# A change to a kernel

A Trainium2 kernel in raw Bass. Each change is traced through the code before it is run; then its result is given, and at the end why.

## The inputs

From the reference program:

~~~python
kernel_name = 'mk_xattn_ffn_d1_seqx_r8_d8a6bd'
~~~

The reference program's inputs, by name, type and shape:

~~~text
x: float32 [4, 512, 128]
ctx_1024: float32 [4, 154, 128]
mask_SxS2_ik0: int32 [512, 154]
L0_xattn_Wq: float32 [128, 128]
L0_xattn_bq: float32 [128]
L0_xattn_Wk: float32 [128, 128]
L0_xattn_bk: float32 [128]
L0_xattn_Wv: float32 [128, 128]
L0_xattn_bv: float32 [128]
L0_xattn_Wo: float32 [128, 128]
L0_xattn_bo: float32 [128]
L0_ffn_Wg: float32 [128, 16]
L0_ffn_W1: float32 [16, 128, 256]
L0_ffn_b1: float32 [16, 256]
L0_ffn_W11: float32 [16, 128, 256]
L0_ffn_b11: float32 [16, 256]
L0_ffn_W2: float32 [16, 256, 128]
L0_ffn_b2: float32 [16, 128]
L0_ffn_Ws1: float32 [128, 512]
L0_ffn_bs1: float32 [512]
L0_ffn_Ws11: float32 [128, 512]
L0_ffn_bs11: float32 [512]
L0_ffn_Ws2: float32 [512, 128]
L0_ffn_bs2: float32 [128]
~~~

## The kernel

This version passes the check below. Parts that the changes do not touch are left out, as marked.

~~~python
from contextlib import ExitStack
import concourse.bass as bass
from concourse import mybir
ALU = mybir.AluOpType
ACT = mybir.ActivationFunctionType
AX = mybir.AxisListType
F32 = mybir.dt.float32
F32R = mybir.dt.float32r
BF16 = mybir.dt.bfloat16
I32 = mybir.dt.int32
U32 = mybir.dt.uint32
P = 128
B, S, D = 4, 512, 128
NH, DK = 16, 8
SK = 154
SKP = 160
NG, HG = 4, 4
NE, H = 16, 256
NX = 18
NT = B * S // P
QT = S // P
TOK = B * S
EPS = 1e-5
MASKED = -float(2 ** 100)
BIG = 1e30
TILES = 2 * TOK // P + NE
# ... lines 27 to 29 left out
FILL = 8
XW = D + 2
NB = 3 * NE
C_ID = 0
C_MQ = 128
C_MK = 129
C_SELM = 130
C_SELO = 134
C_EPS = 138
C_DESC = 139
C_UP = 155
C_T128 = 283
C_TILE = C_T128 + NE
C_SPARE = C_TILE + TILES
C_DEST = C_SPARE + TILES
C_QUAD = C_DEST + 2 * NT
C_PART = C_QUAD + HG
C_WHO = C_PART + 3
C_ROW = C_WHO + 1
C_FIRST = C_ROW + 1
C_LAST = C_FIRST + 1
C_END = C_LAST + 32
V_BQ, V_BK, V_B1, V_B11 = 0, 4, 8, 12
V_END = 16
CW = SKP + P
# ... lines 55 to 62 left out
        self.eng, self.sem, self.base, self.i, self.per, self.k = eng, sem, 0, 0, 0, 0
# ... lines 64 to 72 left out
def reach(eng, sem, i, per, k):
    if isinstance(i, int) and i * per + k <= 0:
        return
    eng.wait_ge(sem, i * per + k)
# ... lines 77 to 82 left out
def build(nc, x, ctx_t, wq, wk, wv, wo, mask_q, mask_k, bias_cols, bv_rows, bo_rows, bs_rows, wg,
          b_rows, w_shared, w_up, w_down, consts, out):
    stack = ExitStack()
    with stack:
        def sb(name, shape, dt=F32):
            return stack.enter_context(nc.sbuf_tensor(name, shape, dt))
        def sem(name):
            return stack.enter_context(nc.semaphore(name))
        slot_dram = nc.dram_tensor("slot_rows", (SLOTS, XW), F32, kind="Internal").ap()
        result_dram = nc.dram_tensor("result_rows", (SLOTS + 2 * TOK, D), F32, kind="Internal").ap()
        cst = sb("cst", [P, C_END])
        vec = sb("vec", [P, V_END])
        xs = sb("xs", [P, NT, D])
        x_hi, x_lo = sb("x_hi", [P, TOK], F32R), sb("x_lo", [P, TOK], F32R)
        bn, mv = sb("bn", [P, NT, 6]), sb("mv", [P, NT, 2])
        std, rstd, nmr = sb("std", [P, NT]), sb("rstd", [P, NT]), sb("nmr", [P, NT])
        xr = [sb(f"xr{k}", [P, NT, XW]) for k in range(2)]
# ... lines 100 to 102 left out
        cum, nb, thr = (sb(n, [P, B + 1, NE]) for n in ("cum", "nb", "thr"))
        end, delta, q_new, q_jump = (sb(n, [P, B, NE]) for n in ("end", "delta", "q_new", "q_jump"))
        q_last, q_step = sb("q_last", [P, B + 1, NE]), sb("q_step", [P, NE])
        rank, piece = sb("rank", [P, QT, NE]), sb("piece", [P, QT, NE])
        scr, past = sb("scr", [P, NE, NE]), sb("past", [P, B, NE])
        te_part, te_one, te_col = sb("te_part", [P, B]), sb("te_one", [P, B + 1]), sb("te_col", [P, 1])
        slot_f, slot = sb("slot_f", [P, 2, NT]), sb("slot", [P, 2, NT], U32)
        on_t = sb("on_t", [P, S])
        xn_b = on_t[:, :].rearrange("p (q d) -> p q d", q=QT)
        zero = sb("zero", [P, FILL * XW])
        bsr = sb("bsr", [NB, D])
        wg_s, wg_hl = sb("wg_s", [P, NE]), sb("wg_hl", [P, 2 * NE], F32R)
        w_raw = sb("w_raw", [P, 2, WE])
        up_b, one_b = sb("up_b", [P, P], BF16), sb("one_b", [P, P], BF16)
        w = sb("w", [P, 2, 2, 2 * H], F32R)
        wd = sb("wd", [P, NE, 2 * D])
        wr = sb("wr", [P, NE, WU])
        b_raw = sb("b_raw", [NB, D])
        b_part, b_sel = (sb(n, [NB, D], BF16) for n in ("b_part", "b_sel"))
        b_all = sb("b_all", [P, D], BF16)
        attention = ExitStack()
# ... lines 124 to 129 stand in the diff
        wq_hi, wq_lo = sa("wq_hi", [P, NG * P], F32R), sa("wq_lo", [P, NG * P], F32R)
        wk_hi, wk_lo = sa("wk_hi", [P, NG * P], F32R), sa("wk_lo", [P, NG * P], F32R)
        wv_hi, wv_lo = sa("wv_hi", [P, D], F32R), sa("wv_lo", [P, D], F32R)
# ... lines 133 to 154 stand in the diff
        on = sa("on", [P, QT, D])
        attention.close()
# ... lines 157 to 163 left out
        yo = sb("yo", [P, 4, D])
        xo = sb("xo", [P, NT, 2, D])
# ... lines 166 to 172 stand in the diff
         xn_done, xt_done, xhi_done, xlo_done, ctx_hi_done, ctx_split, k_mm,
         k_part_done, k_stack_done, ks_done, ksl_done, v_mm, v_done, rinv_done, vx_done, vl_done, q_mm,
         q_part_done, qs_done, smax_mm, max_done, mt_mm, qmax_done, st_mm, exp_done, pv_mm, os_done, ot_mm,
# ... lines 176 to 182 stand in the diff
            "k_stack_done ks_done ksl_done v_mm v_done rinv_done vx_done vl_done q_mm q_part_done qs_done smax_mm "
# ... lines 184 to 190 stand in the diff
        ld_r = [sem(f"ld_r{c}") for c in range(B)]
        returned = [sem(f"returned{r}") for r in range(4)]
        ident = cst[:, C_ID:C_ID + P]
        def up_weights(n):
            e = block_of(n)
            return wr[:, e, :] if e < NE else wu[:, rung(n) % RW, :]
# ... lines 197 to 218 stand in the diff
            def load_rows(g):
                if g >= 2:
                    sp.wait_ge(tx_mm, g - 1)
                    sp.wait_ge(meta_done, g - 1)
                sp.dma_start(xg[:, g % 2, :, :], rows[GROUPS[g]]).then_inc(ld_g[g % 2], 16)
            ring = [n for n in range(RUN) if block_of(n) >= NE]
            def load_weights(d):
                n = block_of(ring[d])
                e = sp.value_load(te[0:1, n:n + 1], min_val=0, max_val=NE - 1)
                if d >= RW:
                    sp.wait_ge(eh_done, 2 * (ring[d - RW] + 1))
                sp.dma_start(wu[:, d % RW, :], w_up[bass.ds(e, 1), :, :].rearrange("a p n -> (a p) n")
                             ).then_inc(ld_u[d % RW], 16)
            sp.wait_ge(tile_known, 1)
            for d in range(RW):
                load_weights(d)
            sp.wait_ge(sent, 2 * NT * 16)
# ... lines 236 to 244 left out
            for r in range(4):
                sp.wait_ge(returned[r], (RUN - r + 3) // 4 * 16)
            pairs = result_dram[SLOTS:SLOTS + 2 * TOK, :].rearrange("(p t k) d -> p t k d", t=NT, k=2)
            for c in range(B):
                sp.dma_start(xo[:, QT * c:QT * c + QT, :, :], pairs[:, QT * c:QT * c + QT, :, :]).then_inc(ld_r[c], 16)
            for c in range(B):
                sp.wait_ge(out_done, c + 1)
                sp.dma_start(out[:, QT * c:QT * c + QT, :], xs[:, QT * c:QT * c + QT, :]).then_inc(stored, 16)
            sp.wait_ge(zeroed, 16)
            sp.wait_ge(stored, 16 * B)
        @block.vector
        def _(dve):
            chain = Chain(dve, dve_step)
            link = chain.then
            def statistics(tiles, rows):
# ... lines 260 to 278 stand in the diff
                return xs[:, bass.ds((b + nb) * QT + q, 1), :].rearrange("p a d -> p (a d)")
            def batch_statistics(b, nb):
                reach(dve, x1_done, b, 1, nb + 1)
                statistics(range(QT), (batch_rows(b, nb, q) for q in range(QT))).then_inc(ln_step, 1)
                reach(dve, ln_step, b, 3, 3 * nb + 1)
                for q in range(QT):
# ... lines 285 to 291 stand in the diff
                                         op0=ALU.mult, op1=ALU.mult).then_inc(ln_step, 1)
                reach(dve, ln_step, b, 3, 3 * nb + 3)
                reach(dve, turned_lo, b, 1, nb)
                reach(dve, copied, b, 1, nb)
                for q in range(QT):
                    last = dve.tensor_scalar(xn_b[:, q, :], batch_rows(b, nb, q), rstd[:, q:q + 1], nmr[:, q:q + 1],
                                             ALU.mult, ALU.add)
                last.then_inc(normed, 1)
            def batch_low(b, nb):
                reach(dve, turned_hi, b, 1, nb + 1)
                tok = bass.ds((b + nb) * S, S)
                dve.tensor_tensor(x_lo[:, tok], ps[:, T_, :], x_hi[:, tok].bitcast(F32), ALU.subtract).then_inc(turned_lo, 1)
# ... lines 304 to 308 left out
            def largest(b, of, m, one):
                tiles = slice(QT * b, QT * b + QT)
                link(dve.tensor_reduce(four(m, b), of[:, tiles, :], AX.X, ALU.max))
                link(dve.tensor_tensor(one[:, tiles, :], of[:, tiles, :], four_rows(m, b), ALU.is_equal))
            def first_of_largest(b, one):
                tiles = slice(QT * b, QT * b + QT)
# ... lines 315 to 317 left out
            def read_logits(b):
                tiles = slice(QT * b, QT * b + QT)
# ... lines 320 to 323 left out
            def pick(b, step):
                tiles = slice(QT * b, QT * b + QT)
# ... lines 326 to 339 left out
            def gates(b):
# ... lines 341 to 343 left out
                tiles = slice(QT * b, QT * b + QT)
# ... lines 345 to 348 left out
            def slots(b, step):
                tiles = slice(QT * b, QT * b + QT)
# ... lines 351 to 374 left out
                else:
# ... lines 376 to 378 left out
                    dve.tensor_copy(slot[:, :, tiles], slot_f[:, :, tiles]).then_inc(slots_done, 1)
            def next_blocks(b):
# ... lines 381 to 383 left out
                link(dve.tensor_tensor(q_last[:, b + 1, :], q_last[:, b, :], q_step[:, :], ALU.add))
            def tile_experts():
                link(dve.tensor_scalar(past[:, :, :], end[:, :, :], cst[:, C_ROW:C_ROW + 1], None, ALU.is_le))
                link(dve.tensor_reduce(te_part[:, :], past[:, :, :], AX.X, ALU.add))
                link(dve.scalar_tensor_tensor(out=te_one[:, 0:B], in0=past[:, :, NE - 1], scalar=-float(NE), in1=te_part[:, :],
                                              op0=ALU.mult, op1=ALU.add))
# ... lines 390 to 442 stand in the diff
                                                in1=bor[:, :].unsqueeze(1).to_broadcast([P, B, D]),
                                                op0=ALU.add, op1=ALU.add)
            def key_stack(b, m):
                reach(dve, k_part_done, b, 4, m + 1)
                reach(dve, ks_done, b, 16, 4 * m - 4)
                dve.scalar_tensor_tensor(out=k_stack[:, m % 2, :], in0=ps[:, Q_, 0:SKP],
                                         scalar=vec[:, V_BK + m % 4:V_BK + m % 4 + 1], in1=k_part[:, m % 2, :].bitcast(F32),
                                         op0=ALU.add, op1=ALU.subtract).then_inc(k_stack_done, 1)
            def q_stack(b, m):
                reach(dve, q_part_done, b, 4, m + 1)
                reach(dve, st_mm, b, 20, 5 * m + 5 - 20)
                dve.scalar_tensor_tensor(out=qs[:, m % 4, :], in0=ps[:, Q_, :],
                                         scalar=vec[:, V_BQ + m % 4:V_BQ + m % 4 + 1], in1=q_part[:, m % 2, :].bitcast(F32),
                                         op0=ALU.add, op1=ALU.subtract).then_inc(qs_done, 1)
            def row_max(b, m, q):
                for a in range(2):
                    reach(dve, smax_mm, b, 32, 8 * m + 2 * q + a + 1)
                    dve.tensor_reduce(mpad[:, m % 2, q, 96 + 2 * a:98 + 2 * a],
                                      ps[:, KS_ + a, 0:2 * SK].rearrange("p (c k) -> p c k", c=2),
                                      AX.X, ALU.max, negate=True).then_inc(max_done, 1)
# ... lines 463 to 478 left out
            def add_attention(b, nb):
                reach(dve, x1_mm, b, 1, nb + 1)
                tiles = bass.ds((b + nb) * QT, QT)
                dve.tensor_tensor(xs[:, tiles, :], ps[:, T_, :].rearrange("p (q d) -> p q d", q=QT), xs[:, tiles, :],
                                  ALU.add).then_inc(x1_done, 1)
            def bias_step(k):
# ... lines 485 to 494 left out
                else:
                    ins = dve.tensor_tensor(b_raw[:, :], b_raw[:, :], b_part[:, :], ALU.subtract)
                ins.then_inc(b_step, 1)
            def batch(b):
                last = b == B - 1
                for g in range(NG):
# ... lines 501 to 508 stand in the diff
                        gates(b - 2)
                    if g == 1 and b >= 2:
# ... lines 511 to 514 left out
                        key_stack(b, g + 2)
                    if g == 3 and b:
# ... lines 517 to 522 stand in the diff
                        next_blocks(b - 2)
                    if g == 3 and b:
# ... lines 525 to 530 stand in the diff
                        add_attention(b, -1)
                        batch_statistics(b, -1)
# ... lines 533 to 549 left out
                    if b == 0 and g in (1, 2):
                        if g == 1:
                            dve.wait_ge(ld_b, 32)
# ... lines 553 to 575 stand in the diff
            def linear_half(k):
                u = k % 4
# ... lines 578 to 581 left out
                dve.scalar_tensor_tensor(out=f_h[:, k % RF, :], in0=ps[:, AB_ + 2 * (k % 2) + 1, :],
                                         scalar=vec[:, V_B11 + u:V_B11 + u + 1], in1=f_s[:, k % 2, :],
                                         op0=ALU.add, op1=ALU.mult).then_inc(h_done, 1)
            def add_shared(c):
                dve.wait_ge(w2_mm, 2 * c + 2)
                rows = xs[:, QT * c:QT * c + QT, :]
                dve.tensor_tensor(rows, ps[:, SUM_[c % 2], :].rearrange("p (q d) -> p q d", q=QT), rows,
                                  ALU.add).then_inc(x2_done, 1)
# ... lines 590 to 631 left out
            def meta(g):
                dve.wait_ge(ld_g[g % 2], 16 * (g // 2) + 16)
                cols = slice(4 * g, 4 * g + 4)
# ... lines 635 to 638 left out
            def hidden(n):
# ... lines 640 to 642 left out
                for c in range(2):
                    dve.wait_ge(esilu_done, 2 * n + c + 1)
                    cols = slice(P * c, P * c + P)
# ... lines 646 to 669 left out
        def _(pool):
            def key_stacks(b, m):
                reach(pool, k_stack_done, b, 4, m + 1)
                reach(pool, st_mm, b, 20, 5 * m + 5 - 20)
                for j in range(HG):
                    pool.tensor_scalar(ks[:, HG * (m % 4) + j, :], k_stack[:, m % 2, :],
                                       cst[:, C_SELM + j:C_SELM + j + 1],
                                       cst[:, C_SELO + j:C_SELO + j + 1], ALU.mult, ALU.add).then_inc(ks_done, 1)
                reach(pool, ks_done, b, 16, 4 * m + 4)
                pool.tensor_tensor(ksl[:, m % 4, :, :], ks[:, HG * (m % 4):HG * (m % 4) + HG, P:SKP].bitcast(F32),
                                   cst[:, C_LAST:C_LAST + 32].unsqueeze(1).to_broadcast([P, HG, 32]),
                                   ALU.add).then_inc(ksl_done, 1)
            def context_low(b):
                pool.wait_ge(ctx_hi_done, b + 1)
                pool.tensor_tensor(c_lo[:, :], ctx_s[:, b, :], c_hi[:, :].bitcast(F32), ALU.subtract).then_inc(ctx_split, 1)
            def values(b, m):
                reach(pool, v_done, b, 1, m // 4 + 1)
                reach(pool, pv_mm, b, 20, 5 * m + 5 - 20)
                cols = slice(32 * (m % 4), 32 * (m % 4) + 32)
                pool.tensor_copy(vx[:, HG * (m % 4):HG * (m % 4) + HG, 0:DK],
                                 v_all[:, 0, cols].rearrange("p (h d) -> p h d", d=DK)).then_inc(vx_done, 1)
                pool.tensor_tensor(vl[:, m % 4, :, 0:DK],
                                   v_all[:, 1, cols].rearrange("p (j d) -> p j d", d=DK),
                                   cst[:, C_QUAD:C_QUAD + HG].unsqueeze(2).to_broadcast([P, HG, DK]),
                                   ALU.mult).then_inc(vl_done, 1)
            def split_weights(e):
                pool.wait_ge(ld_f[e], 16)
                pool.tensor_copy(w[:, e, 0, :], w_raw[:, e, 0:2 * H]).then_inc(w_split, 1)
                pool.wait_ge(w_split, 2 * e + 1)
                pool.tensor_tensor(w[:, e, 1, :], w_raw[:, e, 0:2 * H], w[:, e, 0, :].bitcast(F32), ALU.subtract).then_inc(w_split, 1)
            def send(c, pairs):
                pool.wait_ge(slots_done, c + 1)
                pool.wait_ge(copied, c + 1)
                for i in pairs:
                    t, k = QT * c + i // 2, i % 2
                    pool.indirect_dma_start(out=slot_dram[:, :],
                                            out_offset=bass.IndirectOffsetOnAxis(ap=slot[:, k, t:t + 1], axis=0),
                                            in_=xr[k][:, t, :], in_offset=None).then_inc(sent, 16)
            def batch(b):
                last = b == B - 1
                for g in range(NG):
                    if not last or g + 2 < NG:
                        key_stacks(b, g + 2)
                    if not last or g + 1 < NG:
                        values(b, g + 1)
                    if g == 1 and b < B - 1:
                        context_low(b + 1)
                    if g and b >= 2:
# ... lines 718 to 731 stand in the diff
            send(B - 1, range(2 * QT))
            for n in range(RUN):
                pool.wait_ge(yo_done, n + 1)
                pool.indirect_dma_start(out=result_dram[:, :],
                                        out_offset=bass.IndirectOffsetOnAxis(ap=dest[:, n:n + 1], axis=0),
# ... lines 737 to 747 stand in the diff
            def copy_rows(b, nb):
                for k in range(2):
                    last = act.activation(xr[k][:, bass.ds((b + nb) * QT, QT), 0:D], xn_b[:, :, :], ACT.Copy)
                last.then_inc(copied, 1)
            def gate_exp(b):
                act.wait_ge(ex_in, b + 1)
# ... lines 754 to 769 stand in the diff
                reach(act, k_stack_done, b, 4, m - 1)
                act.activation(k_part[:, m % 2, :], ps[:, Q_, 0:SKP], ACT.Identity, bias=mbk[:, m % 4:m % 4 + 1],
                               scale=cst[:, C_MK:C_MK + 1]).then_inc(k_part_done, 1)
            def q_hi(b, m):
                reach(act, q_mm, b, 4, m + 1)
                reach(act, qs_done, b, 4, m - 1)
                act.activation(q_part[:, m % 2, :], ps[:, Q_, :], ACT.Identity, bias=mbq[:, m % 4:m % 4 + 1],
                               scale=cst[:, C_MQ:C_MQ + 1]).then_inc(q_part_done, 1)
            def q_max_rows(b, m):
                reach(act, mt_mm, b, 4, m + 1)
                act.activation(qs[96:128, m % 4, :], ps[96:128, M_, :], ACT.Copy).then_inc(qmax_done, 1)
            def exponent(b, g, t):
# ... lines 782 to 784 left out
                act.activation(pf[:, n % RP, :], ps[:, ST_ + n % 2, :], ACT.Exp, scale=DK ** -0.5).then_inc(exp_done, 1)
# ... lines 786 to 790 left out
            def outputs(b, g):
                reach(act, pv_mm, b, 20, 5 * g + 5)
                reach(act, ot_mm, b, 4, g)
                act.activation(o_s[:, :], ps[:, O_, :], ACT.Copy).then_inc(os_done, 1)
            def turned_outputs(b, nb):
                reach(act, ont_mm, b, 1, nb + 1)
                reach(act, x1_mm, b, 1, nb)
                act.activation(on_t[:, :], ps[:, T_, :], ACT.Copy).then_inc(ont_done, 1)
            def batch(b):
                last = b == B - 1
                for g in range(NG):
# ... lines 802 to 809 left out
                        outputs(b, g - 1)
                    if g == 1 and b:
# ... lines 812 to 818 stand in the diff
                    if next2:
                        q_hi(b, g + 2)
# ... lines 821 to 826 stand in the diff
                        copy_rows(b, -1)
# ... lines 828 to 838 stand in the diff
            for b in range(B):
                batch(b)
            def silu(k):
# ... lines 842 to 844 left out
                act.activation(f_s[:, k % 2, :], ps[:, AB_ + 2 * (k % 2), :], ACT.Silu,
                               bias=vec[:, V_B1 + u:V_B1 + u + 1]).then_inc(silu_done, 1)
# ... lines 847 to 862 left out
            def x_group(g):
                act.wait_ge(tx_mm, g + 1)
                if g >= 2:
                    act.wait_ge(lin_mm, 4 * (g - 1))
                act.activation(x_t[:, g % 2, :], ps[:, TX_ + g % 2, :], ACT.Copy).then_inc(xgt_done, 1)
            def silu_tile(n):
                act.wait_ge(gate_mm, n + 1)
                for c in range(2):
                    if n >= 2:
                        act.wait_ge(eh_done, 2 * (n - 2) + c + 1)
                    cols = slice(P * c, P * c + P)
                    act.activation(e_s[:, n % 2, cols], ps[:, A_ + n % 2, cols], ACT.Silu,
                                   bias=up_weights(n)[:, 2 * H + c:2 * H + c + 1]).then_inc(esilu_done, 1)
# ... lines 876 to 881 left out
        def _(pe):
            def split_mm(out_ap, w_hi_ap, w_lo_ap, m_hi_ap, m_lo_ap, start=True, stop=True):
                pe.matmul(out_ap, w_hi_ap, m_hi_ap, start=start, stop=False)
                pe.matmul(out_ap, w_hi_ap, m_lo_ap, start=False, stop=False)
# ... lines 886 to 896 stand in the diff
                w = slice(P * (m % 4), P * (m % 4) + P)
# ... lines 898 to 903 stand in the diff
            def values(b, nb):
                reach(pe, qmax_done, b, 4, 4 * nb)
                reach(pe, lg_done, b, 1, nb - 1)
                for a, w in enumerate((slice(0, P), slice(SKP, SKP + P))):
                    last = split_mm(ps[:, M_, D * a:D * a + D], c_hi[:, w], c_lo[:, w], wv_hi[:, :], wv_lo[:, :])
                last.then_inc(v_mm, 1)
# ... lines 910 to 930 left out
            def scores(b, m, t):
# ... lines 932 to 941 left out
                pe.matmul(o, lhs, qs[:, g, :], start=t == 0, stop=True).then_inc(st_mm, 1)
# ... lines 943 to 956 left out
            def turn_out(b, m):
                reach(pe, os_done, b, 4, m + 1)
                reach(pe, on_done, b, 4, m)
                if m % 4 == 0:
# ... lines 961 to 966 stand in the diff
            def turn_normed(b, nb):
                reach(pe, normed, b, 1, nb + 1)
                if nb:
                    reach(pe, on_done, b, 4, 1)
                for q in range(QT):
                    last = pe.transpose(ps[:, T_, P * q:P * q + P], xn_b[:, q, :], ident)
# ... lines 973 to 1009 left out
            def batch(b):
                last = b == B - 1
                for g in range(NG):
                    next1, next2 = not last or g + 1 < NG, not last or g + 2 < NG
                    scores(b, g, 2)
                    if next2:
                        keys(b, g + 2)
# ... lines 1017 to 1020 left out
                    if g == 3 and not last:
# ... lines 1022 to 1027 stand in the diff
                    if g == 1 and b:
                        project(b, -1)
# ... lines 1030 to 1047 left out
                        weighted(b, g, t)
                    if next2:
# ... lines 1050 to 1071 stand in the diff
            for b in range(B):
                batch(b)
            def first(k):
# ... lines 1075 to 1077 left out
                for m, done in ((0, a_mm), (1, b_mm)):
                    cols = slice(H * m + P * u, H * m + P * u + P)
                    split_mm(ps[:, AB_ + 2 * (k % 2) + m, :], w[:, e, 0, cols], w[:, e, 1, cols], x_hi[:, tok],
                             x_lo[:, tok]).then_inc(done, 1)
# ... lines 1082 to 1135 left out
            def up(n):
                g = n // 4
                weights, d = up_weights(n), rung(n)
# ... lines 1139 to 1210 left out
def kernel(x, ctx_1024, mask_SxS2_ik0, L0_xattn_Wq, L0_xattn_bq, L0_xattn_Wk, L0_xattn_bk, L0_xattn_Wv, L0_xattn_bv,
# ... lines 1212 to 1222 left out
    ctx_t = np.zeros((D, B, CW), np.float32)
# ... lines 1224 to 1233 left out
    arrays = {
# ... lines 1235 to 1243 left out
        "bv_rows": np.tile(np.asarray(L0_xattn_bv), (P, 1)),
        "bo_rows": np.tile(np.asarray(L0_xattn_bo), (P, 1)),
# ... lines 1246 to 1261 left out
~~~

## The check

Each version is built for the chip and then run in the instruction-level simulator with its race detector on. The run must end, and the outputs must be finite and agree with the reference within bounds. A version can fail by a data race, a semaphore race, a deadlock, NaN or inf, wrong values, a read of memory that it has not written, or a refusal by the build. The simulator fills memory that was never written with NaN and refuses most reads of bytes that still belong to an earlier tile.

## Change 1, to the kernel above

~~~diff
--- before.py
+++ after.py
@@ -124,6 +124,7 @@
         def sa(name, shape, dt=F32):
             return attention.enter_context(nc.sbuf_tensor(name, shape, dt))
         bor, row_nan = sa("bor", [P, D]), sa("row_nan", [P, QT])
+        row_any, row_inv = sa("row_any", [P, QT]), sa("row_inv", [P, QT])
         wo_s, bvr, ctx_s = sa("wo_s", [P, D]), sa("bvr", [P, D]), sa("ctx_s", [P, B, CW])
         identb = sa("identb", [P, P], BF16)
         mq_b, mk_b = sa("mq_b", [P, QT, SK], BF16), sa("mk_b", [P, S], BF16)
@@ -133,22 +134,17 @@
         mbq, mbk = sa("mbq", [P, NG]), sa("mbk", [P, NG])
         mpad = sa("mpad", [P, 2, QT, P])
         vx, vl = sa("vx", [P, NH, 32]), sa("vl", [P, NG, HG, 32])
+        c_hi, c_lo = sa("c_hi", [P, CW], F32R), sa("c_lo", [P, CW], F32R)
+        k_part, k_stack = sa("k_part", [P, 2, SKP], F32R), sa("k_stack", [P, 2, SKP])
+        ks, ksl = sa("ks", [P, NH, SKP], F32R), sa("ksl", [P, NG, HG, 32], F32R)
+        v_all = sa("v_all", [P, 2, D])
+        q_part, qs = sa("q_part", [P, 2, S], F32R), sa("qs", [P, NG, S], F32R)
         setup = ExitStack()
         def ss(name, shape, dt=F32):
             return setup.enter_context(nc.sbuf_tensor(name, shape, dt))
         wq_raw, wk_raw, wv_raw = ss("wq_raw", [P, NG * P]), ss("wk_raw", [P, NG * P]), ss("wv_raw", [P, D])
         mq_raw, mk_raw = ss("mq_raw", [P, QT, SK], I32), ss("mk_raw", [P, S], I32)
-        key_on = ss("key_on", [P, QT, SK])
-        row_any, row_inv = ss("row_any", [P, QT]), ss("row_inv", [P, QT])
         setup.close()
-        c_hi, c_lo = sa("c_hi", [P, CW], F32R), sa("c_lo", [P, CW], F32R)
-        k_part, k_stack = sa("k_part", [P, 2, SKP], F32R), sa("k_stack", [P, 2, SKP])
-        ks, ksl = sa("ks", [P, NH, SKP], F32R), sa("ksl", [P, NG, HG, 32], F32R)
-        v_all = sa("v_all", [P, 2, D])
-        q_part, qs = sa("q_part", [P, 2, S], F32R), sa("qs", [P, NG, S], F32R)
-        tokens = ExitStack()
-        xn = tokens.enter_context(nc.sbuf_tensor("xn", [P, NT, D], F32))
-        tokens.close()
         pf = sa("pf", [P, RP, S])
         o_s = sa("o_s", [P, S])
         rinv = sa("rinv", [P, QT, HG])
@@ -166,7 +162,6 @@
         f_s, f_h = sb("f_s", [P, 2, S]), sb("f_h", [P, RF, S])
         ps = stack.enter_context(nc.psum_tensor("ps", [P, 8, 512], F32))
         Q_, M_, KS_, ST_, O_, T_ = 0, 1, 2, 4, 6, 7
-        X_ = (0, 4, 5, 6)
         AB_, SUM_ = 2, (0, 6)
         TX_, A_, B_, Y_ = 0, 2, 4, 6
         (ld_x, ld_c, ld_w, ld_m, ld_ctx, ld_b, zeroed, dve_step, cleared, scanned, consts_done, whi_done, ln_var, ln_std, ln_step, normed, turned_mm, turned_hi, turned_lo, lgt_mm,
@@ -176,7 +171,7 @@
          on_done, ont_mm, ont_done, x1_mm, x1_done, w_split, b_step, lg_done, ex_in, ex_done, copied, sel_done,
          rank_mm, rank_read, slots_done, sent, tile_known, te_summed, te_mm, a_mm, b_mm, silu_done, h_done, w2_mm,
          x2_done, tx_mm, xgt_done, meta_done, gate_mm, lin_mm, esilu_done, eh_done,
-         ey_mm, yo_done, out_done, stored, ld_d) = (sem(n) for n in (
+         ey_mm, yo_done, out_done, stored, ld_wk, ld_wq, ld_xr, ld_cr, ld_wr, pool_cleared, bias_done, wlo_done, ld_d) = (sem(n) for n in (
             "ld_x ld_c ld_w ld_m ld_ctx ld_b zeroed dve_step cleared scanned "
             "consts_done whi_done ln_var ln_std ln_step normed turned_mm turned_hi turned_lo lgt_mm "
             "xn_done xt_done xhi_done xlo_done ctx_hi_done ctx_split k_mm k_part_done "
@@ -184,7 +179,7 @@
             "max_done mt_mm qmax_done st_mm exp_done pv_mm os_done ot_mm on_done ont_mm ont_done x1_mm x1_done "
             "w_split b_step lg_done ex_in ex_done copied sel_done rank_mm rank_read slots_done sent tile_known te_summed te_mm a_mm b_mm "
             "silu_done h_done w2_mm x2_done tx_mm xgt_done meta_done "
-            "gate_mm lin_mm esilu_done eh_done ey_mm yo_done out_done stored ld_d").split())
+            "gate_mm lin_mm esilu_done eh_done ey_mm yo_done out_done stored ld_wk ld_wq ld_xr ld_cr ld_wr pool_cleared bias_done wlo_done ld_d").split())
         ld_f = [sem(f"ld_f{par}") for par in range(2)]
         ld_g = [sem(f"ld_g{par}") for par in range(2)]
         ld_u = [sem(f"ld_u{r}") for r in range(RW)]
@@ -197,22 +192,27 @@
         block = stack.enter_context(nc.Block())
         @block.sync
         def _(sp):
-            sp.dma_start(xs[:, :, :], x).then_inc(ld_x, 16)
+            sp.dma_start(xs[:, 0:QT, :], x[:, 0:QT, :]).then_inc(ld_x, 16)
             sp.dma_start(cst[:, :], consts).then_inc(ld_c, 16)
+            sp.dma_start(wk_raw[:, :], wk).then_inc(ld_wk, 16)
+            sp.dma_start(wq_raw[:, :], wq).then_inc(ld_wq, 16)
             sp.dma_start(vec[:, :], bias_cols).then_inc(ld_c, 16)
-            for dst, src in ((wk_raw, wk), (wv_raw, wv), (wq_raw, wq), (bor, bo_rows), (wg_s, wg), (wo_s, wo),
-                             (bvr, bv_rows)):
-                sp.dma_start(dst[:, :], src).then_inc(ld_w, 16)
+            sp.dma_start(ctx_s[:, 0:1, :], ctx_t[:, 0:1, :]).then_inc(ld_ctx, 16)
             sp.dma_start(mq_raw[:, :, :], mask_q).then_inc(ld_m, 16)
             sp.dma_start(mk_raw[:, :], mask_k).then_inc(ld_m, 16)
-            sp.dma_start(ctx_s[:, :, :], ctx_t).then_inc(ld_ctx, 16)
+            for dst, src in ((wv_raw, wv), (bvr, bv_rows), (wg_s, wg)):
+                sp.dma_start(dst[:, :], src).then_inc(ld_w, 16)
+            sp.dma_start(xs[:, QT:NT, :], x[:, QT:NT, :]).then_inc(ld_xr, 16)
+            sp.dma_start(ctx_s[:, 1:B, :], ctx_t[:, 1:B, :]).then_inc(ld_cr, 16)
+            for dst, src in ((bor, bo_rows), (wo_s, wo)):
+                sp.dma_start(dst[:, :], src).then_inc(ld_wr, 16)
             for e in range(2):
                 sp.dma_start(w_raw[:, e, :], w_shared[e, :, :]).then_inc(ld_f[e], 16)
             sp.dma_start(b_raw[:, :], b_rows).then_inc(ld_b, 16)
             sp.dma_start(bsr[:, :], bs_rows).then_inc(ld_b, 16)
             sp.dma_start(wd[:, :, :], w_down.rearrange("e p n -> p e n")).then_inc(ld_d, 16)
             sp.dma_start(wr[:, :, :], w_up.rearrange("e p n -> p e n")).then_inc(ld_d, 16)
-            sp.wait_ge(cleared, 1)
+            sp.wait_ge(pool_cleared, 1)
             sp.dma_start(slot_dram.rearrange("(p a s) n -> p a (s n)", p=P, s=FILL),
                          zero[:, :].unsqueeze(1).to_broadcast([P, TILES // FILL, FILL * XW])).then_inc(zeroed, 16)
             rows = slot_dram.rearrange("(g j p) n -> g p j n", p=P, j=4)
@@ -260,19 +260,23 @@
                 for t, row in zip(tiles, rows):
                     last = dve.bn_stats(bn[:, t, :], row)
                 return last
-            def first_statistics():
-                link(statistics(range(NT), (xs[:, t, :] for t in range(NT))))
-                for t in range(NT):
+            def block_statistics(c):
+                tiles = range(QT * c, QT * c + QT)
+                link(statistics(tiles, (xs[:, t, :] for t in tiles)))
+                for t in tiles:
                     last = dve.bn_aggr(mv[:, t, :], bn[:, t, :])
-                last.then_inc(ln_var, 1)
-            def first_scales():
-                dve.wait_ge(ln_std, 1)
-                link(dve.reciprocal(rstd[:, :], std[:, :]))
-                link(dve.scalar_tensor_tensor(out=nmr[:, :], in0=mv[:, :, 0], scalar=-1.0, in1=rstd[:, :],
+                return last
+            def scales(count, cols):
+                dve.wait_ge(ln_std, count)
+                link(dve.reciprocal(rstd[:, cols], std[:, cols]))
+                link(dve.scalar_tensor_tensor(out=nmr[:, cols], in0=mv[:, cols, 0], scalar=-1.0, in1=rstd[:, cols],
                                               op0=ALU.mult, op1=ALU.mult))
             def norm_block(c):
-                for t in range(QT * c, QT * c + QT):
-                    last = dve.tensor_scalar(xn[:, t, :], xs[:, t, :], rstd[:, t:t + 1], nmr[:, t:t + 1],
+                if c:
+                    dve.wait_ge(xt_done, c)
+                for q in range(QT):
+                    t = QT * c + q
+                    last = dve.tensor_scalar(xn_b[:, q, :], xs[:, t, :], rstd[:, t:t + 1], nmr[:, t:t + 1],
                                              ALU.mult, ALU.add)
                 last.then_inc(xn_done, 1)
             def batch_rows(b, nb, q):
@@ -285,7 +289,7 @@
                     last = dve.bn_aggr(mv[:, q, :], bn[:, q, :])
                 last.then_inc(ln_var, 1)
             def batch_norm(b, nb):
-                reach(dve, ln_std, b, 1, nb + 2)
+                reach(dve, ln_std, b, 1, nb + 3)
                 dve.reciprocal(rstd[:, 0:QT], std[:, 0:QT]).then_inc(ln_step, 1)
                 reach(dve, ln_step, b, 3, 3 * nb + 2)
                 dve.scalar_tensor_tensor(out=nmr[:, 0:QT], in0=mv[:, 0:QT, 0], scalar=-1.0, in1=rstd[:, 0:QT],
@@ -390,53 +394,54 @@
                 dve.tensor_reduce(te_col[:, :], te_one[:, :], AX.X, ALU.add).then_inc(te_summed, 1)
             def low_block(c):
                 dve.wait_ge(xhi_done, c + 1)
-                dve.tensor_tensor(x_lo[:, c * S:(c + 1) * S], ps[:, X_[c], :],
+                dve.tensor_tensor(x_lo[:, c * S:(c + 1) * S], ps[:, T_, :],
                                   x_hi[:, c * S:(c + 1) * S].bitcast(F32), ALU.subtract).then_inc(xlo_done, 1)
             dve.memset(mpad[:, :, :, :], 0.0)
-            dve.memset(vx[:, :, :], 0.0)
-            dve.memset(vl[:, :, :, :], 0.0)
-            dve.memset(one_b[:, :], 1.0)
             for v, first in ((cum, 0), (nb, 1), (thr, P)):
                 dve.memset(v[:, 0, :], float(first))
-            dve.memset(b_all[:, :], 0.0)
-            link(dve.memset(zero[:, :], 0.0))
-            dve.memset(vx[:, :, DK:DK + 1], 1.0)
-            for j in range(HG):
-                last = dve.memset(vl[32 * j:32 * j + 32, :, j, DK:DK + 1], 1.0)
-            last.then_inc(cleared, 1)
             dve.wait_ge(ld_x, 16)
-            first_statistics()
-            weights = ((wk_hi, wk_lo, wk_raw), (wv_hi, wv_lo, wv_raw), (wq_hi, wq_lo, wq_raw),
-                       (wg_hl[:, 0:NE], wg_hl[:, NE:2 * NE], wg_s))
-            dve.wait_ge(whi_done, 1)
-            for hi, lo, raw in weights:
+            block_statistics(0).then_inc(ln_var, 1)
+            for count, (hi, lo, raw) in enumerate(((wk_hi, wk_lo, wk_raw), (wq_hi, wq_lo, wq_raw))):
+                if count:
+                    scales(1, slice(0, QT))
+                    norm_block(0)
+                dve.wait_ge(whi_done, count + 1)
                 dve.tensor_tensor(lo[:, :], raw[:, :], hi[:, :].bitcast(F32), ALU.subtract)
-            first_scales()
-            norm_block(0)
             dve.wait_ge(ld_c, 32)
-            dve.tensor_copy(up_b[:, :], cst[:, C_UP:C_UP + P])
-            dve.tensor_copy(q_last[:, 0, :], cst[:, C_TILE:C_TILE + NE])
-            dve.tensor_copy(te_one[:, B:B + 1], cst[:, C_FIRST:C_FIRST + 1])
-            for k in range(2):
-                dve.tensor_copy(xr[k][:, :, D + 1:D + 2], cst[:, C_DEST + NT * k:C_DEST + NT * k + NT].unsqueeze(2))
+            dve.tensor_scalar(mbk[:, :], vec[:, V_BK:V_BK + NG], cst[:, C_MK:C_MK + 1], None, ALU.mult)
+            dve.tensor_scalar(mbq[:, :], vec[:, V_BQ:V_BQ + NG], cst[:, C_MQ:C_MQ + 1], None,
+                              ALU.mult).then_inc(bias_done, 1)
             dve.tensor_copy(identb[:, :], ident)
-            dve.tensor_scalar(mbq[:, :], vec[:, V_BQ:V_BQ + NG], cst[:, C_MQ:C_MQ + 1], None, ALU.mult)
-            dve.tensor_scalar(mbk[:, :], vec[:, V_BK:V_BK + NG], cst[:, C_MK:C_MK + 1], None, ALU.mult)
             low_block(0)
-            dve.wait_ge(ld_m, 32)
-            link(dve.tensor_scalar(key_on[:, :, :], mq_raw[:, :, :], 0.0, None, ALU.not_equal))
-            link(dve.tensor_reduce(row_any[:, :], key_on[:, :, :], AX.X, ALU.max))
-            link(dve.reciprocal(row_inv[:, :], row_any[:, :]))
-            link(dve.tensor_tensor(row_nan[:, :], row_any[:, :], row_inv[:, :], ALU.mult))
-            link(dve.tensor_scalar(row_nan[:, :], row_nan[:, :], -1.0, None, ALU.add))
-            low = 96 + HG
-            for i in range(2):
-                dve.memset(mpad[:, i, :, low + SK - P:low + SK - P + 1], MASKED)
-                dve.tensor_scalar(mpad[:, i, :, low:low + SK - P], mq_raw[:, :, P:SK], 0.0, MASKED, ALU.is_equal, ALU.mult)
-            for dst, src in ((mq_b[:, :, :], mq_raw[:, :, :]), (mk_b[:, :], mk_raw[:, :])):
-                last = dve.tensor_scalar(dst, src, 0.0, MASKED, ALU.is_equal, ALU.mult)
-            last.then_inc(consts_done, 1)
-            norm_block(1)
+            def masks():
+                dve.wait_ge(ld_m, 32)
+                for dst, src in ((mq_b[:, :, :], mq_raw[:, :, :]), (mk_b[:, :], mk_raw[:, :])):
+                    last = dve.tensor_scalar(dst, src, 0.0, MASKED, ALU.is_equal, ALU.mult)
+                last.then_inc(consts_done, 1)
+                low = 96 + HG
+                for i in range(2):
+                    dve.memset(mpad[:, i, :, low + SK - P:low + SK - P + 1], MASKED)
+                    dve.tensor_scalar(mpad[:, i, :, low:low + SK - P], mq_raw[:, :, P:SK], 0.0, MASKED, ALU.is_equal,
+                                      ALU.mult)
+            def other_lows():
+                dve.wait_ge(whi_done, 4)
+                for hi, lo, raw in ((wv_hi[:, :], wv_lo[:, :], wv_raw[:, :]),
+                                    (wg_hl[:, 0:NE], wg_hl[:, NE:2 * NE], wg_s[:, :])):
+                    last = dve.tensor_tensor(lo, raw, hi.bitcast(F32), ALU.subtract)
+                last.then_inc(wlo_done, 1)
+            def routing_constants():
+                dve.tensor_copy(up_b[:, :], cst[:, C_UP:C_UP + P])
+                dve.tensor_copy(q_last[:, 0, :], cst[:, C_TILE:C_TILE + NE])
+                dve.tensor_copy(te_one[:, B:B + 1], cst[:, C_FIRST:C_FIRST + 1])
+                dve.memset(one_b[:, :], 1.0)
+                for k in range(2):
+                    dve.tensor_copy(xr[k][:, :, D + 1:D + 2], cst[:, C_DEST + NT * k:C_DEST + NT * k + NT].unsqueeze(2))
+            def empty_rows():
+                link(dve.tensor_reduce(row_nan[:, :], mq_b[:, :, :], AX.X, ALU.max))
+                link(dve.tensor_scalar(row_any[:, :], row_nan[:, :], 0.0, None, ALU.is_equal))
+                link(dve.reciprocal(row_inv[:, :], row_any[:, :]))
+                link(dve.tensor_tensor(row_nan[:, :], row_any[:, :], row_inv[:, :], ALU.mult))
+                link(dve.tensor_scalar(row_nan[:, :], row_nan[:, :], -1.0, None, ALU.add))
             def add_bias(q):
                 rows = xs[:, :, :].rearrange("p (b q) d -> p b q d", q=QT)[:, :, q, :]
                 return dve.scalar_tensor_tensor(out=rows, in0=rows, scalar=row_nan[:, q:q + 1],
@@ -501,8 +506,18 @@
                     next1, next2 = not last or g + 1 < NG, not last or g + 2 < NG
                     if g == 3 and b:
                         read_logits(b - 1)
+                    if b == 0 and g:
+                        if g == 1:
+                            scales(2, slice(QT, NT))
+                        norm_block(g)
                     if next1:
                         row_max(b, g + 1, 1)
+                    if b == 0 and g == 0:
+                        dve.wait_ge(ld_xr, 16)
+                        block_statistics(1)
+                    if b == 1 and g == 0:
+                        add_bias(0)
+                        add_bias(1)
                     if g == 3 and b:
                         pick(b - 1, 0)
                     if g == 0 and b >= 2:
@@ -517,6 +532,14 @@
                         pick(b - 1, 1)
                     if next1:
                         row_max(b, g + 1, 2)
+                    if b == 0 and g == 0:
+                        block_statistics(2)
+                    if b == 0 and g == 3:
+                        dve.wait_ge(ld_wr, 32)
+                        empty_rows()
+                    if b == 1 and g == 0:
+                        add_bias(2)
+                        add_bias(3)
                     if g == 0 and b >= 2:
                         slots(b - 2, 0)
                     if g == 1 and b >= 2:
@@ -525,6 +548,12 @@
                         pick(b - 1, 2)
                     if next1:
                         row_max(b, g + 1, 3)
+                    if b == 0 and g == 0:
+                        block_statistics(3).then_inc(ln_var, 1)
+                    if b == 0 and g:
+                        low_block(g)
+                    if b == 0 and g == 3:
+                        routing_constants()
                     if g == 0 and b >= 2:
                         slots(b - 2, 1)
                     if g == 1 and b:
@@ -553,23 +582,17 @@
                             link(dve.tensor_tensor(b_raw[:, :], b_raw[:, :], bsr[:, :], ALU.add))
                         for k in range(5 * g - 5, 5 * g):
                             bias_step(k)
-            norm_block(2)
             key_stack(0, 0)
-            norm_block(3)
+            masks()
+            other_lows()
             q_stack(0, 0)
-            low_block(1)
             row_max(0, 0, 0)
             key_stack(0, 1)
             row_max(0, 0, 1)
-            low_block(2)
             row_max(0, 0, 2)
             q_stack(0, 1)
             row_max(0, 0, 3)
             value_rows(0, 0)
-            low_block(3)
-            for q in range(QT):
-                last = add_bias(q)
-            link(last)
             row_max(0, 1, 0)
             for b in range(B):
                 batch(b)
@@ -718,14 +741,20 @@
                         if g == 1 and b == 2:
                             pool.wait_ge(zeroed, 16)
                         send(b - 2, range(3 * g - 3, min(3 * g, 2 * QT)))
+            pool.memset(vx[:, :, :], 0.0)
+            pool.memset(vl[:, :, :, :], 0.0)
+            pool.memset(zero[:, :], 0.0).then_inc(pool_cleared, 1)
+            pool.wait_ge(pool_cleared, 1)
+            pool.memset(vx[:, :, DK:DK + 1], 1.0)
+            pool.tensor_copy(vl[:, :, :, DK:DK + 1], cst[:, C_QUAD:C_QUAD + HG].unsqueeze(1).unsqueeze(3).to_broadcast([P, NG, HG, 1])).then_inc(cleared, 1)
+            context_low(0)
+            pool.wait_ge(ld_c, 32)
+            key_stacks(0, 0)
+            key_stacks(0, 1)
+            pool.wait_ge(cleared, 1)
+            values(0, 0)
             split_weights(0)
             split_weights(1)
-            pool.wait_ge(cleared, 1)
-            pool.wait_ge(ld_c, 32)
-            context_low(0)
-            key_stacks(0, 0)
-            key_stacks(0, 1)
-            values(0, 0)
             for b in range(B):
                 batch(b)
             send(B - 2, range(2 * QT))
@@ -737,11 +766,11 @@
                                         in_=yo[:, n % 4, :], in_offset=None).then_inc(returned[n % 4], 16)
         @block.scalar
         def _(act):
-            def std_dev(n):
-                act.activation(std[:, 0:n], mv[:, 0:n, 1], ACT.Sqrt, bias=cst[:, C_EPS:C_EPS + 1]).then_inc(ln_std, 1)
+            def std_dev(cols):
+                act.activation(std[:, cols], mv[:, cols, 1], ACT.Sqrt, bias=cst[:, C_EPS:C_EPS + 1]).then_inc(ln_std, 1)
             def batch_std(b, nb):
-                reach(act, ln_var, b, 1, nb + 2)
-                std_dev(QT)
+                reach(act, ln_var, b, 1, nb + 3)
+                std_dev(slice(0, QT))
             def batch_high(b, nb):
                 reach(act, turned_mm, b, 1, nb + 1)
                 act.activation(x_hi[:, bass.ds((b + nb) * S, S)], ps[:, T_, :], ACT.Copy).then_inc(turned_hi, 1)
@@ -754,16 +783,14 @@
                 act.activation(ex[:, QT * b:QT * b + QT], m2[:, QT * b:QT * b + QT], ACT.Exp).then_inc(ex_done, 1)
             def high_block(c):
                 act.wait_ge(xt_done, c + 1)
-                act.activation(x_hi[:, c * S:(c + 1) * S], ps[:, X_[c], :], ACT.Copy).then_inc(xhi_done, 1)
-            act.wait_ge(ld_w, 112)
-            for hi, raw in ((wk_hi, wk_raw), (wv_hi, wv_raw), (wq_hi, wq_raw), (wg_hl[:, 0:NE], wg_s)):
-                last = act.activation(hi[:, :], raw[:, :], ACT.Copy)
-            last.then_inc(whi_done, 1)
+                act.activation(x_hi[:, c * S:(c + 1) * S], ps[:, T_, :], ACT.Copy).then_inc(xhi_done, 1)
+            act.wait_ge(ld_wk, 16)
+            act.activation(wk_hi[:, :], wk_raw[:, :], ACT.Copy).then_inc(whi_done, 1)
             act.wait_ge(ld_c, 32)
             act.wait_ge(ln_var, 1)
-            std_dev(NT)
-            high_block(0)
-            act.wait_ge(consts_done, 1)
+            std_dev(slice(0, QT))
+            act.wait_ge(ld_wq, 16)
+            act.activation(wq_hi[:, :], wq_raw[:, :], ACT.Copy).then_inc(whi_done, 1)
             act.wait_ge(ld_ctx, 16)
             def k_hi(b, m):
                 reach(act, k_mm, b, 4, m + 1)
@@ -812,7 +839,11 @@
                         turned_outputs(b, -1)
                     exponent(b, g, 2)
                     if g == 1 and not last:
+                        if b == 0:
+                            act.wait_ge(ld_cr, 16)
                         context_high(b, 1)
+                    if b == 0 and g:
+                        high_block(g)
                     exponent(b, g, 3)
                     if g == 2 and b:
                         batch_high(b, -1)
@@ -821,6 +852,9 @@
                     if next1:
                         q_max_rows(b, g + 1)
                     exponent(b, g, 4)
+                    if b == 0 and g == 0:
+                        act.wait_ge(ln_var, 2)
+                        std_dev(slice(QT, NT))
                     if g == 3 and last:
                         gate_exp(b - 1)
                     if g == 2 and b:
@@ -828,11 +862,13 @@
                     if g == 1 and b:
                         batch_std(b, -1)
             context_high(0, 0)
-            high_block(1)
+            act.wait_ge(ld_w, 48)
+            for hi, raw in ((wv_hi[:, :], wv_raw), (wg_hl[:, 0:NE], wg_s)):
+                act.activation(hi, raw[:, :], ACT.Copy).then_inc(whi_done, 1)
+            high_block(0)
+            act.wait_ge(bias_done, 1)
             k_hi(0, 0)
-            high_block(2)
             q_hi(0, 0)
-            high_block(3)
             k_hi(0, 1)
             q_hi(0, 1)
             q_max_rows(0, 0)
@@ -886,11 +922,12 @@
                 return pe.matmul(out_ap, w_lo_ap, m_hi_ap, start=False, stop=stop)
             def turn_block(c):
                 pe.wait_ge(xn_done, c + 1)
+                if c >= 2:
+                    pe.wait_ge(on_done, c - 1)
                 for q in range(QT):
-                    last = pe.transpose(ps[:, X_[c], P * q:P * q + P], xn[:, QT * c + q, :], ident)
+                    last = pe.transpose(ps[:, T_, P * q:P * q + P], xn_b[:, q, :], ident)
                 last.then_inc(xt_done, 1)
             pe.wait_ge(ld_c, 32)
-            turn_block(0)
             def keys(b, m):
                 reach(pe, ctx_split, b, 1, m // 4 + 1)
                 reach(pe, qs_done, b, 4, m)
@@ -898,6 +935,8 @@
                 split_mm(ps[:, Q_, 0:SKP], wk_hi[:, w], wk_lo[:, w], c_hi[:, 0:SKP], c_lo[:, 0:SKP]).then_inc(k_mm, 1)
             def queries(b, m):
                 reach(pe, k_stack_done, b, 4, m + 1)
+                if b == 0 and m >= NG:
+                    pe.wait_ge(xlo_done, m // 4 + 1)
                 tok = bass.ds(b * S + m // 4 * S, S)
                 w = slice(P * (m % 4), P * (m % 4) + P)
                 split_mm(ps[:, Q_, :], wq_hi[:, w], wq_lo[:, w], x_hi[:, tok], x_lo[:, tok]).then_inc(q_mm, 1)
@@ -961,6 +1000,8 @@
                     reach(pe, x1_done, b, 1, m // 4)
                 if m % 4 == 1:
                     reach(pe, turned_lo, b, 1, m // 4)
+                if b == 0 and 0 <= m < QT - 1:
+                    pe.wait_ge(xlo_done, m + 2)
                 for q in range(QT):
                     last = pe.transpose(ps[:, T_, P * q:P * q + P], o_s[:, P * q:P * q + P], ident)
                 last.then_inc(ot_mm, 1)
@@ -1022,6 +1063,8 @@
                         values(b, 1)
                     if g == 1 and b:
                         turn_batch(b, -1)
+                    if b == 0 and g:
+                        turn_block(g)
                     scores(b, g, 3)
                     if next1:
                         score_rows(b, g + 1, 2)
@@ -1050,22 +1093,21 @@
                         score_rows(b, g + 2, 0)
                     if g == 2 and b:
                         logits(b, -1)
+            pe.wait_ge(whi_done, 1)
+            turn_block(0)
+            keys(0, 0)
             pe.wait_ge(xlo_done, 1)
+            queries(0, 0)
             pe.wait_ge(consts_done, 1)
-            keys(0, 0)
-            turn_block(1)
-            turn_block(2)
-            queries(0, 0)
-            turn_block(3)
             score_rows(0, 0, 0)
             keys(0, 1)
             score_rows(0, 0, 1)
             queries(0, 1)
             score_rows(0, 0, 2)
+            pe.wait_ge(wlo_done, 1)
             values(0, 0)
             score_rows(0, 0, 3)
             turn_max(0, 0)
-            pe.wait_ge(xlo_done, B)
             scores(0, 0, 0)
             scores(0, 0, 1)
             score_rows(0, 1, 0)
~~~

### Trace

1. Hunks in order.
 - SBUF: `row_any` and `row_inv` move to `sa`. `c_hi`…`qs` now precede `setup`, so they no longer overlay the raw weights. `key_on` and `xn` go.
 - `X_` goes; block transposes use bank `T_` = 7. New semaphores: `ld_wk, ld_wq, ld_xr, ld_cr, ld_wr, pool_cleared, bias_done, wlo_done`.
 - Sync: loads of `xs` and `ctx_s` are split, and the zero fill waits on `pool_cleared`.
 - Vector: statistics per block, `xn_b` instead of `xn`, `ln_std` count raised by one, setup recast as `masks`, `other_lows`, `routing_constants`, `empty_rows`; `add_bias` moves to batch 1; `norm_block` and `low_block` move into batch 0.
 - Pool: takes over clearing `vx`, `vl`, `zero`, and copies ones into `vl` from `cst`.
 - Scalar: highs in separate steps, `std_dev(cols)`, `high_block` in batch 0.
 - PE: new waits on `xlo_done`, `whi_done`, `wlo_done`, `on_done`; `turn_block` in batch 0.

2. Semaphore names: eight names are added before `ld_d` in the tuple and the same eight in the same order in the string. The binding matches.

3. Overlay of `setup`. `pf` is now the first tensor over `wq_raw`, `wk_raw` and the mask raws. Could an exponential overwrite `mq_raw` while `mpad` is being filled, since `consts_done` fires earlier? `exponent(0,0,0)` needs `scores`, which PE issues after `turn_max(0, 0)`. That consumes maxima from `row_max(0, 0, 3)`, queued on Vector behind `masks()` and `other_lows()`. The wait of `turn_max` itself is in left-out lines. Nothing printed contradicts the order.

4. Weight highs: `whi_done` becomes 1 after `wk_hi`, 2 after `wq_hi`, 3 and 4 after `wv_hi` and the router half. Vector waits `count + 1` = 1, then 2, then 4 in `other_lows`. All increments come from Scalar alone. `ld_w` receives three DMAs = 48, which Scalar awaits in full; `ld_wr` two = 32, awaited before `empty_rows`.

5. Statistics: `ln_var` is 1 after block 0 and 2 after block 3; `ln_std` follows with 1 and 2. `batch_std(1,-1)` awaits 1 + (-1) + 3 = 3, and `batch_norm(1,-1)` awaits `ln_std` 3. The first `batch_statistics` adds the third `ln_var`. Counts agree.

6. Bank 7, first trips. `turn_block(0)` raises `xt_done` to 1; `high_block(0)` reads, `low_block(0)` reads after `xhi_done` 1. PE passes `xlo_done` 1 before `queries(0, 0)`, so `turn_block(1)` at g = 1 is clear of these readers. `turn_out(0,0)` waits `xlo_done` 2, so x block 1 has been read. `turn_block(2)` waits `on_done` 1 and `turn_out(0,1)` waits `xlo_done` 3. Last: `turn_block(3)` waits `on_done` 2, `turn_out(0,2)` waits `xlo_done` 4. The alternation is closed at each step.

7. `xn_b`, one block in size: `norm_block(c)` waits `xt_done` c, the completion of the transposes that read the previous contents. For c = 1 it needs 1, for c = 3 it needs 3. `scales(2, slice(QT, NT))` precedes block 1 and needs the std issued at the end of Scalar's g = 0. Vector reaches it at g = 1 and PE's `turn_block(1)` is behind both; no cycle is visible.

8. Queries at b = 0: m = 4 waits `xlo_done` 2. PE reaches that at g = 2, after `turn_block(1)` at g = 1, and Vector's `low_block(1)` is in its g = 1. `queries(0,5)` at g = 3 also needs 2. Satisfied.

9. Pool setup, in its new order:
 - `pool.memset(vx…)`, `pool.memset(vl…)`, `pool.memset(zero…).then_inc(pool_cleared, 1)`, `pool.wait_ge(pool_cleared, 1)`.
 - `pool.memset(vx[:, :, DK:DK + 1], 1.0)`.
 - `pool.tensor_copy(vl[:, :, :, DK:DK + 1], cst[:, C_QUAD:C_QUAD + HG]…)`.
 - `context_low(0)`, and only then `pool.wait_ge(ld_c, 32)`.
 
 Shapes first: the source becomes [P, NG, HG, 1] and so is the target, both SBUF, legal for Pool.

10. Who writes `cst` before that read? Only `sp.dma_start(cst[:, :], consts).then_inc(ld_c, 16)`, second on the Sync queue. Does anything ahead of the copy on Pool imply its completion? The sole earlier wait is `pool_cleared`, which Pool's own memset raises. The printed Pool body begins with `def key_stacks` and runs through definitions to these memsets, so no wait hides between. `context_low(0)` waits `ctx_hi_done`, but it comes after the copy. The old code wrote these ones with `dve.memset(vl[32 * j:32 * j + 32, :, j, DK:DK + 1], 1.0)`, which read no constant, so the late `ld_c` wait was harmless there.

11. Could timing still make it ordered? Pool's memsets cover 512 + 512 + 8 × 130 = 1040 elements per partition, about 2064 in all, near 2 µs at one element per cycle. The DMA has a fixed cost of about 2 µs, mostly completion latency, as the Trainium skill's DMA page states, and it queues behind the `xs` load. Pool has waited for no semaphore that shows the DMA's landing. The two accesses to columns `C_QUAD` to `C_QUAD + 3` are therefore unordered whichever comes first, and the read may well find bytes not yet written.

12. Remaining places. `add_bias` at b = 1, g = 0 follows `empty_rows` at b = 0, g = 3; its last result is linked. For an empty row, `row_any` is 0, the reciprocal inf, the product NaN, as intended before. `mbk` and `mbq` are covered by `bias_done`. The second context load is covered by `ld_cr` at Scalar's g = 1, ahead of Pool's `context_low(1)`, which waits for `ctx_hi_done` 2. `values(0, 0)` awaits `cleared`, so the ones column is complete once written.

13. Weighing: steps 3 to 8 and 12 leave no printed fault. Steps 9 to 11 leave a read of `cst` by Pool with no ordering against the load that fills it, present on every schedule. The race detector should report it; if the unfilled bytes are noticed first, the symptom would be an unwritten read or NaN through `vl`. The forecast is a data race on `cst`, between the constants load and the copy into `vl`.

Verdict before the run: it fails with a data race (chance of passing: 4 in 100).

### Result

The version read memory that it had not written, or went out of bounds.

~~~text
RuntimeError: Attempt to read data for sbuf tensor cst (id: 6) accessed memory that's uninitialized
~~~

## Trying a fix

Steps 9 to 11 found this. The message's `cst` (id 6) is the source of Pool's `tensor_copy` into `vl`, read before `ld_c` reaches 32. The existing wait has to stand ahead of that copy; moving it there keeps the clearing on Pool and still covers `key_stacks`.

~~~diff
--- before.py
+++ after.py
@@ -747,7 +747,7 @@
             pool.wait_ge(pool_cleared, 1)
             pool.memset(vx[:, :, DK:DK + 1], 1.0)
+            pool.wait_ge(ld_c, 32)
             pool.tensor_copy(vl[:, :, :, DK:DK + 1], cst[:, C_QUAD:C_QUAD + HG].unsqueeze(1).unsqueeze(3).to_broadcast([P, NG, HG, 1])).then_inc(cleared, 1)
             context_low(0)
-            pool.wait_ge(ld_c, 32)
             key_stacks(0, 0)
             key_stacks(0, 1)
~~~

The full count of 32 covers both loads on `ld_c`, so the columns at `C_QUAD` have landed before the copy. Neither load waits for Pool, and `pool_cleared` is raised earlier, so no cycle arises. No count or space changes. The remaining risk is a second fault hidden until now, such as the unlinked `add_bias` results in batch 1, whose ordering likely rests on left-out lines; a pass is the likelier outcome. Chance of passing: 86 in 100.

The patched version read memory that it had not written, or went out of bounds.

~~~text
RuntimeError: Attempt to read data for sbuf tensor b_all (id: 62) accessed memory that's partially uninitialized
~~~

### A second try, on top of the first

The first fault is gone: `cst` is no longer named, and a second fault that it hid now shows. The message names `b_all` (id 62), partially unwritten. `b_all` is `[P, D]`, 128 partitions, while its source tensors `b_raw`, `b_part` and `b_sel` have `NB = 3 * NE` = 48 rows. The bias steps therefore likely fill only 48 partitions and leave 80 to the clearing. Change 1 deleted `dve.memset(b_all[:, :], 0.0)` with the other early memsets. Those of `vx`, `vl` and `zero` went to Pool and that of `one_b` to `routing_constants`; this one has no successor. The repair must clear all of `b_all` before the bias steps at b = 0. Vector's start is chosen because the first link in `block_statistics(0)` follows it and keeps it ahead of them.

~~~diff
--- before.py
+++ after.py
@@ -398,4 +398,5 @@
                                   x_hi[:, c * S:(c + 1) * S].bitcast(F32), ALU.subtract).then_inc(xlo_done, 1)
             dve.memset(mpad[:, :, :, :], 0.0)
+            dve.memset(b_all[:, :], 0.0)
             for v, first in ((cum, 0), (nb, 1), (thr, P)):
                 dve.memset(v[:, 0, :], float(first))
~~~

All 128 partitions of `b_all` are written before any bias step, and Vector's chain wait in `block_statistics(0)` orders the clearing ahead of them. No semaphore count, space total or cross-engine wait changes. The other deleted memsets all have successors. What remains is a possible race reported later, such as the unlinked `add_bias` results, whose ordering likely comes from semaphores in left-out lines; that weighs less than the evidence for a pass. Chance of passing: 87 in 100.

The patched version passed the check.

The pass confirms that both the moved wait and the restored clear satisfy the check; the patched version was not run on a chip. Both are cures. All that the moved wait gives up is an early start of the copy: `context_low(0)` waits for `ctx_hi_done`, which Scalar raises after its own `ld_c` wait. That the bias steps fill only 48 partitions was a guess at left-out lines. The clear was not run without the moved wait.

## Why change 1 failed

The rule for the first fault: only the full semaphore increment shows that a DMA's data is there, as the Trainium skill's page on DMA bandwidth and descriptors states. `ld_c` gets 16 from each of two DMAs, so 32 means that both have landed. Before the change Vector wrote the ones with memsets, which read no constant, so Pool's later wait was early enough.

The rule for the second: where a buffer is filled only in part and a later instruction reads the rest too, that rest must in most cases be written first, here by the clear. The old kernel cleared `b_all` on Vector before `link(dve.memset(zero[:, :], 0.0))`, and that link's wait stood ahead of the bias steps.

A chip has the same missing order and could copy stale bytes into `vl`, hence wrong outputs (not run).

The trace in hindsight. Steps 9 to 11 reached the first cause. Step 13 went wrong in ranking: "The race detector should report it". Step 11 had already put the memsets, 2064 elements per partition, at "near 2 µs" against a DMA whose fixed cost alone is about 2 µs, with the `xs` load issued before it. The likelier event was a read before the write, and `cst` has no earlier writer. The check refuses such a read, so an unwritten read should have ranked above a data race.

Steps 1 and 12 missed the removed `dve.memset(b_all[:, :], 0.0)`, which nothing printed replaced. The run after the first try failed on exactly that buffer. So the claim of step 13 that "steps 3 to 8 and 12 leave no printed fault" is false too: the deletion is printed in the diff.

Step 12 also says of `add_bias` that "its last result is linked". The change deletes `link(last)`, and the calls at b = 1 have no link. The pass shows only that the check found no fault there; what orders them likely lies in left-out lines.

To carry over. When a memset is replaced by a copy from a loaded constant on another engine, find that engine's wait for the load and check that it stands before the copy. If the buffer has no earlier writer and the copy runs before the load writes it, expect an unwritten read rather than a race report. When a change moves a group of memsets, tick off each deleted one against its replacement.
